# A change to a kernel

A Trainium2 kernel in raw Bass. Each change is traced through the code before it is run; then its result is given, and at the end why.

## The inputs

From the reference program:

~~~python
kernel_name = 'mk_conv_preact_d4_conv_nhwc64_r2_b68665'
~~~

The reference program's inputs, by name, type and shape:

~~~text
x: float32 [1, 256, 256, 32]
L0_conv_src_mask: int32 [1, 256]
L0_conv_norm_scale: float32 [32]
L0_conv_norm_bias: float32 [32]
L0_conv_Wl: float32 [32, 64]
L0_conv_bl: float32 [64]
L0_conv_Wr: float32 [32, 64]
L0_conv_br: float32 [64]
L0_conv_Wlg: float32 [32, 64]
L0_conv_blg: float32 [64]
L0_conv_Wrg: float32 [32, 64]
L0_conv_brg: float32 [64]
L0_conv_Wog: float32 [32, 64]
L0_conv_bog: float32 [64]
L0_conv_out_norm_scale: float32 [64]
L0_conv_out_norm_bias: float32 [64]
L0_conv_Wo: float32 [64, 32]
L0_conv_bo: float32 [32]
L1_conv_src_mask: int32 [1, 256]
L1_conv_norm_scale: float32 [32]
L1_conv_norm_bias: float32 [32]
L1_conv_Wl: float32 [32, 64]
L1_conv_bl: float32 [64]
L1_conv_Wr: float32 [32, 64]
L1_conv_br: float32 [64]
L1_conv_Wlg: float32 [32, 64]
L1_conv_blg: float32 [64]
L1_conv_Wrg: float32 [32, 64]
L1_conv_brg: float32 [64]
L1_conv_Wog: float32 [32, 64]
L1_conv_bog: float32 [64]
L1_conv_out_norm_scale: float32 [64]
L1_conv_out_norm_bias: float32 [64]
L1_conv_Wo: float32 [64, 32]
L1_conv_bo: float32 [32]
L2_conv_src_mask: int32 [1, 256]
L2_conv_norm_scale: float32 [32]
L2_conv_norm_bias: float32 [32]
L2_conv_Wl: float32 [32, 64]
L2_conv_bl: float32 [64]
L2_conv_Wr: float32 [32, 64]
L2_conv_br: float32 [64]
L2_conv_Wlg: float32 [32, 64]
L2_conv_blg: float32 [64]
L2_conv_Wrg: float32 [32, 64]
L2_conv_brg: float32 [64]
L2_conv_Wog: float32 [32, 64]
L2_conv_bog: float32 [64]
L2_conv_out_norm_scale: float32 [64]
L2_conv_out_norm_bias: float32 [64]
L2_conv_Wo: float32 [64, 32]
L2_conv_bo: float32 [32]
L3_conv_W_in: float32 [32, 128]
L3_conv_conv_w: float32 [64, 4]
L3_conv_conv_b: float32 [64]
L3_conv_W_x: float32 [64, 34]
L3_conv_W_dt: float32 [2, 64]
L3_conv_b_dt: float32 [64]
L3_conv_A_log: float32 [64, 16]
L3_conv_D_skip: float32 [64]
L3_conv_W_out: float32 [64, 32]
~~~

## The kernel

This version passes the check below. Parts that the changes do not touch are left out, as marked.

~~~python
from contextlib import ExitStack
import concourse.bass as bass
from concourse import mybir
P = 128
F32 = mybir.dt.float32
BF16 = mybir.dt.bfloat16
I32 = mybir.dt.int32
ALU = mybir.AluOpType
ACT = mybir.ActivationFunctionType
def mamba_layer(nc, shared, dt_dram, out):
    T, N = out.shape[2], out.shape[1]
    DM = 32
    D = 64
# ... lines 14 to 19 left out
    W = 2 * HALF
    DG = 8
# ... lines 22 to 25 left out
    with ExitStack() as ctx:
# ... lines 27 to 55 left out
        hs = sb("hs", [P, H_RING, W])
# ... lines 57 to 60 left out
        py = [ps(f"py{q}", [P, HALF]) for q in range(2)]
# ... lines 62 to 175 left out
        def half(q):
            return slice(q * HALF, (q + 1) * HALF)
        with nc.Block() as block:
            @block.tensor
            def _(pe):
                def pre(k, par, op):
# ... lines 182 to 200 left out
                    else:
# ... lines 202 to 204 left out
                        for n in range(2):
                            rows = slice(D * n, D * n + D)
                            nc.tensor.matmul(misc[n][:, :], w_bc[rows, b, :], act[par][rows, half(q)],
                                             start=True, stop=True).then_inc(misc_ready[n], 1)
                def sum_states(k, par, s):
                    g = S * k + s
                    q, dg = divmod(s, DG)
                    if dg == 0:
# ... lines 213 to 217 left out
                        nc.tensor.matmul(py[q][:, :], w_skip[:, :], act[par][:, half(q)], start=True, stop=False,
                                         skip_group_check=True)
# ... lines 220 to 224 left out
                def steps(k, par, s, first, last):
# ... lines 226 to 235 left out
                    for n in range(2):
                        rows = slice(D * n, D * n + D)
# ... lines 238 to 252 left out
            def _(a):
                a.preload_act_table_set("natural_log_exp_and_others")
                a.wait_ge(shared.x_in, shared.X_LOADS)
                def pre(k, par, op):
                    if op in ("xg0", "xg1"):
                        q = int(op[2])
                        rows = slice(2 * DM * q, 2 * DM * q + 2 * DM)
# ... lines 260 to 342 left out
                def steps(k, par, s, first, last):
# ... lines 344 to 356 left out
            def _(v):
                def gate(k, par, q):
# ... lines 359 to 369 left out
                def steps(k, par, s, first, last):
# ... lines 371 to 383 left out
                def post(k, par, op):
                    if op == "gate1":
                        gate(k, par, 1)
                    else:
# ... lines 388 to 390 left out
                        nc.vector.tensor_tensor(fin[:, :].rearrange("p (n t) -> p n t", n=SUB),
                                                py[1][:, :].rearrange("p (n t) -> p n t", n=SUB),
                                                xm[:, :, bass.ds(SUB * k, SUB)].rearrange("p t n -> p n t"),
                                                ALU.add).then_inc(fin_done, 1)
                schedule(v, "vector", pre, steps, post)
            @block.gpsimd
            def _(g_):
                def steps(k, par, s, first, last):
                    g = S * k + s
                    q, dg = divmod(s, DG)
                    if dg == 0:
                        g_.wait_ge(misc_used[0], use(k, f"cq{q}") + 1)
                        g_.wait_ge(misc_used[1], use(k, f"cq{q}") + 1)
                    g_.wait_ge(h_ready, g + 1)
                    nc.gpsimd.tensor_tensor(hs[:, s % H_RING, :], hs[:, s % H_RING, :], cs[q][:, :],
                                            ALU.mult).then_inc(hc_ready, 1)
                def pre(k, par, op):
# ... lines 408 to 410 left out
                    if op[:-1] == "loss":
                        g_.wait_ge(sp_act_done, k + 1)
                        nc.gpsimd.tensor_tensor(sp_v[:, cols], sp_v[:, cols], sp_u[:, cols], ALU.subtract).then_inc(sp_loss, 1)
                    elif op[:-1] == "log":
                        g_.wait_ge(sp_loss, i)
                        nc.gpsimd.tensor_tensor(dt[:, cols], dt[:, cols], sp_v[:, cols], ALU.subtract).then_inc(sp_log, 1)
                    elif op[:-1] == "dt":
                        g_.wait_ge(sp_log, i)
                        g_.wait_ge(sp_relu, k + 1)
                        nc.gpsimd.tensor_tensor(dt[:, cols], dt[:, cols], sp_x[:, cols], ALU.add).then_inc(dt_ready, 1)
                    else:
                        g_.wait_ge(dt_ready, i)
                        nc.gpsimd.tensor_tensor(dtx[par][:, cols], dt[:, cols], act[par][:, cols], ALU.mult).then_inc(dtx_ready, 1)
                schedule(g_, "gpsimd", pre, steps, lambda *_: None)
            @block.sync
            def _(sp):
                def steps(k, par, s, first, last):
# ... lines 428 to 433 left out
                    rows = dt_dram[par, q, DG * dg:DG * dg + DG, :, :].rearrange("d n c -> d (n c)")
# ... lines 435 to 440 left out
C = 32
HID = 64
BAND = 4
TAPS_B = 2 * BAND + 1
UNIT = 512
HALFROWS = 32
UNITS = 16
LAYERS = 3
TRI_W = ("w_r", "w_rg", "w_l", "w_lg", "w_og")
DIAG = HALFROWS * TAPS_B
# ... lines 451 to 454 left out
def triangle_layers(nc, w, scratch, x3, shared):
    left_dram, corner_dram, r_dram, v_dram = scratch
    T_RING, G_RING, SQ_RING, W_RING = 6, 4, 4, 3
    with ExitStack() as ctx:
# ... lines 459 to 468 left out
        gate = sb("gate", [P, G_RING, UNIT])
        sq = sb("sq", [P, SQ_RING, UNIT])
# ... lines 471 to 476 left out
        var1, var3 = sb("var1", [P, 2, 32]), sb("var3", [P, 4, 32])
        sel1, sel3 = sb("sel1", [P, 2, P]), sb("sel3", [P, 4, P])
        mats = {n: sb(n, [P, P]) for n in TRI_W}
        w_r, w_rg, w_l, w_lg, w_og = (mats[n] for n in TRI_W)
        w_o, w_ob = (sb(n, [P, 2 * C]) for n in ("w_o", "w_ob"))
        vec32, vec64, small = sb("vec32", [P, 3]), sb("vec64", [P, 7]), sb("small", [P, 14])
# ... lines 483 to 486 left out
        bank = [ctx.enter_context(nc.psum_tensor(f"t_bank{i}", [P, UNIT], F32)) for i in range(8)]
        flat = rwin[:, :, :].rearrange("p s k -> p (s k)")
        xd, sd, sl = (flat[:, 2 * DIAG * i:2 * DIAG * (i + 1)].rearrange("p (w d) -> p w d", w=2) for i in range(3))
        left = flat[:, 6 * DIAG:10 * DIAG].rearrange("p (q d) -> p q d", q=4)
# ... lines 491 to 495 left out
        def x_unit(n):
            o = BAND + n * UNIT
            return xc[:, o:o + UNIT]
        def xn_unit(n):
            return xn[:, n * UNIT:(n + 1) * UNIT]
        def first_row(n, g):
            return P * (n // UNITS) + HALFROWS * g + 2 * (n % UNITS)
        def pair(t, p):
            return t[2 * C * p:2 * C * p + 2 * C]
        A3 = list(range(2 * UNITS))
        BLOCKS1 = [list(range(8 * b, 8 * b + 8)) for b in range(4)]
        BLOCKS3 = [list(range(a, b)) for a, b in ((0, 8), (8, 14), (14, 22), (22, 28), (28, 32))]
        A3_STEP = [44 + n if n < 14 else 46 + n for n in A3]
# ... lines 509 to 522 stand in the diff
                steps[s]["left"].append(part)
            for k in range(3):
                steps[14 + k]["lt"].append(k)
            at = 0
# ... lines 527 to 537 stand in the diff
            for t, s in enumerate(where):
                steps[s]["band"].append(t)
            while not any(steps[-1].values()):
                steps.pop()
            return steps
        STEPS = plan()
        tile_step = {t: s for s, st in enumerate(STEPS) for t in st["band"]}
# ... lines 545 to 551 stand in the diff
            filled = [0] * 8
            use, at = {}, {}
            tiles, gates, squares, blocks = 0, 0, 0, 0
            release = {}
            last_tile, last_gate = {}, {}
# ... lines 557 to 559 left out
            def fill(b, key):
                filled[b] += 1
                use[key] = filled[b]
# ... lines 563 to 570 left out
            def take_gate(key):
# ... lines 572 to 574 left out
                at[key] = slot
                release[key] = last_gate.get(slot)
                last_gate[slot] = key
            def take_square(key):
                nonlocal squares
                at[key] = squares
                squares += 1
            for l in range(LAYERS):
                for b, what in ((0, "mean"), (1, "dev"), (3, "bias"), (2, "shift")):
# ... lines 584 to 592 stand in the diff
                        for i in range(2):
                            if part == 0:
                                fill(2 + i, (l, "ldiag", i))
                            elif part == 1:
                                fill(4 + i, (l, "lvar", i))
                            elif part < 4:
                                fill(2 + i, (l, "lval", part - 2, i))
                                fill(4 + i, (l, "lgate", part - 2, i))
                    for k in st["lt"]:
                        fill(1, (l, "lt", k))
                    for n in st["a3"]:
                        for p in range(2):
# ... lines 605 to 610 stand in the diff
                        for p in range(2):
                            fill(4 + p, (l, "gate", n, p))
                            take_gate((l, "sig", n, p))
                    for n in st["val1"]:
                        for p in range(2):
                            fill(2 + p, (l, "val", n, p))
                            stores[take_tile((l, "r", n, p))] += 32
                            use[l, "stored", n, p] = stores[at[l, "r", n, p]]
                        use[l, "stores", n] = tuple(stores)
                    for n in st["v1"]:
                        take_square((l, "sq1", n))
                    for n in st["v3"]:
                        for p in range(2):
# ... lines 624 to 632 stand in the diff
                    for b in st["root3"]:
                        blocks += 1
                        use[l, "root3", b] = (blocks, at[l, "sq3", BLOCKS3[b][-1], 1] + 1)
                for n in A3:
                    for p in range(2):
                        key = (l, "v", n, p)
                        loads[take_tile(key)] += 32
                        use[l, "loaded", n, p] = loads[at[key]]
                for q in range(TILES // 2):
                    slot = chunks % W_RING
                    chunks += 1
                    at[l, "chunk", q] = slot
# ... lines 645 to 650 left out
        use, at, release = numbering()
        last_chunk = TILES // 2 - 1
        full = [sem(f"full{i}") for i in range(8)]
        free = [sem(f"free{i}") for i in range(8)]
# ... lines 655 to 673 left out
        def tile_free(eng, key):
# ... lines 675 to 677 left out
            l, kind, n, p = before
            if kind == "r":
                eng.wait_ge(tile_stored[at[before]], use[l, "stored", n, p])
            else:
                eng.wait_ge(full[2], use[l, "y1", n])
        with nc.Block() as block:
            @block.sync
            def _(sp):
# ... lines 686 to 719 left out
                def store_window(l, q):
                    slot = at[l, "chunk", q]
                    t = 2 * q + 1
                    for tt in (t - 1, t):
                        sp.wait_ge(free[band_bank(tt)], use[l, "band", tt])
# ... lines 725 to 735 left out
                def store_x(n):
                    sp.wait_ge(x_done, 2 * UNITS * (LAYERS - 1) + n + 1)
                    for g in range(4):
                        row = first_row(n, g)
                        sp.dma_start(x3[:, row:row + 2, :].rearrange("c r k -> c (r k)"),
                                     x_unit(n)[C * g:C * g + C, :]).then_inc(x_stored[n // UNITS], 16)
# ... lines 742 to 745 left out
                def store_left(l, q):
                    if q == 0:
                        sp.wait_ge(free[1], use[l, "lt", 2])
# ... lines 749 to 764 left out
                def load_left(l, first):
                    if first == 0:
                        sp.wait_ge(l_stored, 16 * L_STORES * (l + 1))
                    for w_ in range(2):
                        for t in range(first, first + 3):
                            count = len(range(t, P, TAPS_B))
                            o = ((w_ * WIN_B + t) * 2 * TAPS_B + (TAPS_B - t) % TAPS_B) * HID
                            sp.dma_start(lc[t:P:TAPS_B, w_, :, :].rearrange("p d h -> p (d h)"),
                                         bass.AP(left_dram.tensor, left_dram.offset + o,
                                                 [[2 * TAPS_B * TAPS_B * HID, count], [1, TAPS_B * HID]])).then_inc(lc_loaded, 16)
                for l in range(LAYERS):
                    if l > 0:
                        sp.wait_ge(full[3], use[l - 1, "y2", 2 * UNITS - 1])
                        sp.wait_ge(free[3], use[l - 1, "y2", 2 * UNITS - 1])
                    for dst, name in layer_loads:
                        sp.dma_start(dst[tuple(slice(None) for _ in dst.shape)], w[f"l{l}_{name}"]).then_inc(w_loaded, 16)
                    for s, st in enumerate(STEPS):
# ... lines 782 to 794 left out
                        if l == LAYERS - 1:
                            if s == 60:
                                t = TILES - 1
                                sp.wait_ge(full[band_bank(t)], use[l, "band", t])
                                for dst, name in shared.weights:
                                    sp.dma_start(dst[tuple(slice(None) for _ in dst.shape)], w[name]).then_inc(shared.w_in, 16)
                            for n in st["bc3"]:
                                store_x(n)
                                if n == 15:
                                    sp.wait_ge(x_stored[0], 16 * 4 * UNITS)
# ... lines 805 to 810 left out
                sp.wait_ge(x_stored[1], 16 * 4 * UNITS)
# ... lines 812 to 815 left out
            def _(pe):
                def wait_bank(b, key):
                    if use[key] > 1:
                        pe.wait_ge(free[b], use[key] - 1)
# ... lines 820 to 859 left out
                def turn_left(l, k):
                    if k == 0:
                        pe.wait_ge(l_masked, 3 * l + 3)
                    wait_bank(1, (l, "lt", k))
# ... lines 864 to 869 left out
                def rstd_rows(l, kind, n):
                    b, i = (in_block1 if kind == "root1" else in_block3)[n]
                    pe.wait_ge(rstd_done, use[l, kind, b][0])
                    return rstd[:, use[l, kind, b][0] % 2, :], i
                def band(l, t):
# ... lines 875 to 880 left out
                    wait_bank(b, (l, "band", t))
                    for e in range(2):
                        h = 2 * j + e
                        m = nc.tensor.matmul(bank[b][:, e * COLS:(e + 1) * COLS], lwin[:, slot, LROW * h + BAND:LROW * h + BAND + P],
                                             rwin[:, slot, h * COLS:(h + 1) * COLS], start=(e == 0), stop=True, skip_group_check=True)
                    m.then_inc(full[b], 1)
                def project(l, kind, n, mat, first):
                    for p in range(2):
                        wait_bank(first + p, (l, kind, n, p))
                    for g in range(4):
                        hs = g % 2 ^ n % 2
                        m = nc.tensor.matmul(bank[first + g // 2][HID * hs:HID * hs + HID, :],
                                             mat[C * g:C * g + C, HID * (g % 2):HID * (g % 2) + HID],
# ... lines 894 to 899 stand in the diff
                pe.wait_ge(consts, 16 * len(const_loads))
                for l in range(LAYERS):
                    prepare(l)
                    pe.wait_ge(w_scaled, l + 1)
                    for st in STEPS:
# ... lines 905 to 919 stand in the diff
                        for part in st["left"]:
# ... lines 921 to 946 stand in the diff
                        for n in st["v1"]:
                            b, i = in_block1[n]
# ... lines 949 to 980 stand in the diff
                    a.dma_start(dst[tuple(slice(None) for _ in dst.shape)], w[name]).then_inc(consts, 16)
                LOGS, SIGS = "natural_log_exp_and_others", "sigmoid_and_others"
                loaded_set = [None]
                def tables(name):
# ... lines 985 to 987 left out
                def norm_root(l):
                    tables(LOGS)
                    a.wait_ge(full[1], use[l, "dev"])
                    if l == 0:
                        a.wait_ge(zeroed, 2)
                    nc.scalar.activation(gn_scale[:, :], bank[1][:, 0:1], ACT.Ln, bias=eps[:, 0:1]).then_inc(free[1], 1)
                    a.wait_ge(free[1], use[l, "dev"])
# ... lines 995 to 1009 stand in the diff
                def left_side(l, part):
                    for w_ in range(2) if part == 0 else ():
                        a.wait_ge(full[2 + w_], use[l, "ldiag", w_])
                        nc.scalar.activation(xd[:, w_, :], bank[2 + w_][:, 0:DIAG], ACT.Identity, bias=norm_b[:, 0:1])
# ... lines 1014 to 1027 left out
                def gate_free(key):
# ... lines 1029 to 1031 left out
                    l, kind, n, p = before
                    if kind == "sig":
                        a.wait_ge(free[2 + p], use[l, "val", n, p])
                    else:
                        a.wait_ge(full[3], use[l, "y2", n])
                for l in range(LAYERS):
                    norm_root(l)
                    a.wait_ge(bias_done, l + 1)
                    for st in STEPS:
# ... lines 1041 to 1044 left out
                        for n in st["a1"]:
                            a.wait_ge(full[0], use[l, "c1", n])
                            if l > 0:
                                a.wait_ge(x_done, 2 * UNITS * (l - 1) + n + 1)
                            nc.scalar.activation(xn_unit(n), bank[0][:, :], ACT.Identity, bias=norm_b[:, 0:1]).then_inc(free[0], 1)
                        for part in st["left"]:
                            left_side(l, part)
                        for k in st["lt"]:
                            d0, d1 = 4 * k, min(4 * k + 4, TAPS_B)
                            a.wait_ge(full[1], use[l, "lt", k])
                            nc.scalar.copy(left_t[:, :, d0:d1, :].rearrange("p f d h -> p d f h"),
                                           bank[1][:, 0:P * (d1 - d0)].rearrange("p (d f h) -> p d f h", f=2, h=HID)
                                           ).then_inc(free[1], 1)
                        for n in st["a3"]:
                            tables(SIGS)
                            for p in range(2):
                                q = at[l, "sq3", n, p]
# ... lines 1062 to 1067 stand in the diff
                                nc.scalar.activation(gate[:, at[key], :], bank[4 + p][:, :], ACT.Sigmoid, bias=bias[:, 4:5]).then_inc(free[4 + p], 1)
                        for n in st["gate1"]:
                            tables(SIGS)
                            for p in range(2):
                                key = (l, "sig", n, p)
# ... lines 1073 to 1079 stand in the diff
            def _(v):
                nc.vector.memset(zeros, 0.0).then_inc(zeroed, 1)
                nc.vector.memset(xc[:, 0:BAND], 0.0)
                nc.vector.memset(xc[:, BAND + 2 * HALFROWS * COLS:], 0.0)
                nc.vector.memset(eps[:, 0:1], 1e-5)
                nc.vector.memset(eps[:, 1:2], 1e-6).then_inc(zeroed, 1)
                for part in range(4):
                    v.wait_ge(x_loaded[part], 64)
                    for n in range(8 * part, 8 * part + 8):
                        m = nc.vector.bn_stats(stats[:, n, :], x_unit(n))
                m.then_inc(gn_mid, 1)
                def prepare(l):
# ... lines 1092 to 1098 left out
                    nc.vector.scalar_tensor_tensor(group_dev[:, 1:2], group_dev[:, 0:1], group_dev[:, 0:1],
                                                   mean_var[:, 1:2], ALU.mult, ALU.add).then_inc(stat_done, 1)
                    v.wait_ge(consts, 16 * len(const_loads))
                    v.wait_ge(gn_rs, l + 1)
                    nc.vector.tensor_scalar(norm_w[:, :], center32[:, :], gn_scale[:, 0:1], None, ALU.mult).then_inc(gn_out, 1)
                    v.wait_ge(w_loaded, ALL_W * (l + 1))
                    v.wait_ge(full[3], use[l, "bias"])
                    nc.vector.tensor_tensor(bias[:, :], bank[3][:, 0:5], vec64[:, 0:5], ALU.add).then_inc(free[3], 1)
                    v.wait_ge(full[2], use[l, "shift"])
                    nc.vector.tensor_scalar(norm_b[:, :], bank[2][:, 0:1], -1.0, None, ALU.mult).then_inc(free[2], 1)
# ... lines 1109 to 1114 left out
                    nc.vector.tensor_scalar(w_ob[:, :], w_o[:, :], vec64[:, 6:7], None, ALU.mult).then_inc(mask_done, 1)
                    v.wait_ge(mask_done, l + 1)
                    nc.vector.tensor_scalar(w_o[:, :], w_o[:, :], vec64[:, 5:6], None, ALU.mult).then_inc(w_scaled, 1)
                def left_side(l, part):
                    for w_ in range(2) if part == 1 else ():
                        v.wait_ge(lroot_done, 2 * l + w_ + 1)
                        nc.vector.tensor_tensor(xd[:, w_, :], xd[:, w_, :], sd[:, w_, :], ALU.mult).then_inc(lnorm_done, 1)
                    for p in range(2) if part in (2, 3) else ():
# ... lines 1123 to 1125 left out
                        nc.vector.scalar_tensor_tensor(left[:, 2 * p + w_, :], bank[2 + p][:, 0:DIAG], bias[:, 0:1], sl[:, p, :],
                                                       ALU.add, ALU.mult).then_inc(free[2 + p], 1)
# ... lines 1128 to 1132 left out
                    for again in range(2):
                        nc.vector.tensor_tensor(l4, l4, mask_rows[:, :, BAND:BAND + HALFROWS].unsqueeze(3).to_broadcast(
                            [P, 4, HALFROWS, TAPS_B]), ALU.mult).then_inc(l_masked, 1)
# ... lines 1136 to 1138 left out
                    nc.vector.tensor_tensor(l4, l4, mi, ALU.mult).then_inc(l_masked, 1)
                def band(l, t):
                    q, j = divmod(t, 2)
                    b, slot = band_bank(t), at[l, "chunk", q]
                    v.wait_ge(full[b], use[l, "band", t])
                    if j == 0 and use[l, "out", q] > 16 * chunk_dmas(q):
                        v.wait_ge(win_stored[slot], use[l, "out", q] - 16 * chunk_dmas(q))
                    nc.vector.tensor_tensor(vwin[:, slot, UNIT * j:UNIT * j + UNIT].rearrange("p (h k) -> p h k", k=COLS),
                                            bank[b][:, :].rearrange("p (h k) -> p h k", k=COLS),
                                            mask_k[:, :].unsqueeze(1).to_broadcast([P, 2, COLS]), ALU.mult).then_inc(free[b], 1)
                for l in range(LAYERS):
# ... lines 1150 to 1164 stand in the diff
                            for p in range(2):
                                slot = at[l, "v", n, p]
                                v.wait_ge(sq3_done, 4 * UNITS * l + 2 * n + p + 1)
                                v.wait_ge(free[4 + p], use[l, "og", n, p])
                                nc.vector.tensor_tensor(tile[:, slot, :], bank[p][:, :], gate[:, at[l, "open", n, p], :],
                                                        ALU.mult).then_inc(free[p], 1)
                        for n in st["val1"]:
                            for p in range(2):
                                key = (l, "r", n, p)
                                v.wait_ge(free[4 + p], use[l, "gate", n, p])
                                v.wait_ge(full[2 + p], use[l, "val", n, p])
                                tile_free(v, key)
                                nc.vector.scalar_tensor_tensor(tile[:, at[key], :], bank[2 + p][:, :], bias[:, 1:2],
# ... lines 1178 to 1187 stand in the diff
                            if n == 2 * UNITS - 1:
                                m.then_inc(gn_mid, 1)
            @block.gpsimd
            def _(g_):
                def right_stored(l, n):
                    for slot in range(T_RING):
                        if use[l, "stores", n][slot]:
                            g_.wait_ge(tile_stored[slot], use[l, "stores", n][slot])
                def load_window(l, q):
                    slot = at[l, "chunk", q]
# ... lines 1198 to 1201 left out
                    if q >= W_RING:
                        t = 2 * (q - W_RING) + 1
                        g_.wait_ge(full[band_bank(t)], use[l, "band", t])
# ... lines 1205 to 1219 left out
                def build_left(l, q):
                    slot = at[l, "chunk", q]
                    w_, hc = divmod(q, 16)
                    if q == 0:
                        g_.wait_ge(lc_loaded, 16 * LC_LOADS * (l + 1))
                        g_.wait_ge(consts, 16 * len(const_loads))
                    if q >= W_RING:
                        t = 2 * (q - W_RING) + 1
                        g_.wait_ge(full[band_bank(t)], use[l, "band", t])
                    nc.gpsimd.tensor_tensor(lwin[:, slot, :].rearrange("p (h m c) -> p h m c", h=HC, c=TAPS_B),
                                            band_mask[:, :].rearrange("p (m c) -> p m c", c=TAPS_B).unsqueeze(1).to_broadcast(
                                                [P, HC, 15, TAPS_B]),
                                            lc[:, w_, :, HC * hc:HC * hc + HC].rearrange("p c h -> p h c").unsqueeze(2).to_broadcast(
                                                [P, HC, 15, TAPS_B]), ALU.mult).then_inc(l_built, 1)
                for l in range(LAYERS):
                    for s, st in enumerate(STEPS):
                        for n in st["a1"]:
                            q = at[l, "sq1", n]
                            g_.wait_ge(free[0], use[l, "c1", n])
                            if q >= SQ_RING:
# ... lines 1240 to 1246 stand in the diff
                                load_window(l, t // 2)
                                if t < 64:
                                    build_left(l, t // 2)
def _layout(f):
# ... lines 1251 to 1267 left out
    var1, var3, sel1, sel3 = zeros(P, 2, 32), zeros(P, 4, 32), zeros(P, 2, P), zeros(P, 4, P)
    for g in range(4):
        p, half = divmod(g, 2)
        for v in range(2):
            var1[32 * g:32 * g + 32, v, 4 * v + g] = 1 / 32
# ... lines 1273 to 1279 stand in the diff
        o = f"l{layer}_"
        for dst, name in (("w_r", "Wr"), ("w_rg", "Wrg"), ("w_l", "Wl"), ("w_lg", "Wlg"), ("w_og", "Wog")):
            a[o + dst] = np.tile(two_blocks(k(name)), (2, 1))
        a[o + "w_o"] = two_blocks(k("Wo"))
        a[o + "vec32"] = np.tile(np.stack([k("norm_scale"), k("norm_bias"), k("bo")], 1), (4, 1))
# ... lines 1285 to 1289 left out
        rows = np.stack([np.stack([padded[128 * w_ + 64 * p + 32 * half:][:HALFROWS + 2 * BAND]
# ... lines 1291 to 1330 left out
        self.weights, at = [], 0
# ... lines 1332 to 1345 left out
def kernel(**inputs):
# ... lines 1347 to 1359 left out
    dt_dram = nc.dram_tensor("dt_rows", (2, 2, 64, 2, 512), F32, kind="Internal").ap()
# ... lines 1361 to 1363 left out
~~~

## The check

Each version is built for the chip and then run in the instruction-level simulator with its race detector on. The run must end, and the outputs must be finite and agree with the reference within bounds. A version can fail by a data race, a semaphore race, a deadlock, NaN or inf, wrong values, a read of memory that it has not written, or a refusal by the build. The simulator fills memory that was never written with NaN and refuses most reads of bytes that still belong to an earlier tile. The race detector takes semaphore waits and drains, with what follows from them, as order. Queue order serves between TensorE's matmuls and transposes, except in the row-tile case below; on another engine it does not order a compute instruction's write after an earlier compute instruction's read, whatever the distance. It also counts as data races, when nothing orders them, two engines on one PSUM bank and 32-partition quadrant, reads included; two matmuls from different row tiles of one tiling mode into one bank and quadrant; and two Pool instructions in which different Q7 cores both read or both write the same 16 partitions, the cores being counted from each operand's start partition. A wait on an engine's compute instruction covers its earlier compute instructions. Most reads of SBUF or PSUM bytes last written under another tensor's name are refused, padding included.

## Change 1, to the kernel above

~~~diff
--- before.py
+++ after.py
@@ -509,14 +509,18 @@
         in_block1 = {n: (b, i) for b, blk in enumerate(BLOCKS1) for i, n in enumerate(blk)}
         in_block3 = {n: (b, i) for b, blk in enumerate(BLOCKS3) for i, n in enumerate(blk)}
         TILES = 68
-        KINDS = ("lt", "bc1", "bc3", "a1", "left", "a3", "gate1", "val1", "v1", "v3", "root1", "root3", "band")
+        KINDS = ("lt", "bc1", "bc3", "a1", "left", "a3", "gate1", "val1", "v1", "v3", "y1", "y2", "root1", "root3", "band")
         def plan():
             steps = [{k: [] for k in KINDS} for _ in range(90)]
             for n in A3:
-                for kind, lag in (("a1", 0), ("v1", 1), ("bc1", 10), ("gate1", 11), ("val1", 12)):
+                for kind, lag in (("a1", 0), ("gate1", 11), ("val1", 12)):
                     steps[n + lag][kind].append(n)
+                steps[n // 2 * 2 + 10]["bc1"].append(n)
+                steps[n // 4 * 4 + 4]["v1"].append(n)
                 steps[A3_STEP[n]]["a3"].append(n)
-                steps[A3_STEP[n] + 1]["v3"].append(n)
+                steps[A3_STEP[n // 2 * 2 + 1] + 1]["v3"].append(n)
+                steps[A3_STEP[n] + 1]["y1"].append(n)
+                steps[A3_STEP[n + 1] + 1 if n + 1 in A3 else A3_STEP[n] + 2]["y2"].append(n)
             for b, blk in enumerate(BLOCKS1):
                 steps[blk[-1] + 2]["root1"].append(b)
             for part, s in enumerate((1, 2, 10, 11, 12)):
@@ -527,11 +531,10 @@
             for b, blk in enumerate(BLOCKS3):
                 root = A3_STEP[blk[-1]] + 2
                 steps[root]["root3"].append(b)
-                at = max(at, root + 1)
-                for n in blk:
-                    steps[at]["bc3"].append(n)
-                    if at < 78 or len(steps[at]["bc3"]) == 2:
-                        at += 1
+                at = max(at, root)
+                for n in blk[::2]:
+                    steps[at]["bc3"] += [n, n + 1]
+                    at += 2 if at < 78 else 1
             per_step = [2] * 4 + [3] * 8
             where = [s for k, s in zip(per_step, range(29, 41)) for _ in range(k)]
             where += [45 + t // 3 for t in range(32)] + [56, 56, 57, 57]
@@ -545,7 +548,11 @@
         def band_bank(t):
             st = STEPS[tile_step[t]]
             j = st["band"].index(t)
-            return (1, 7, 1)[j] if tile_step[t] < A3_STEP[0] else (7, 2, 3)[j]
+            return (1, 7, 0)[j] if tile_step[t] < A3_STEP[0] else (7, 2, 3)[j]
+        def bc1_bank(n):
+            return (7, 1 if n < 22 else 0)[n % 2]
+        def bc3_bank(n):
+            return (7, 3)[n % 2]
         def chunk_dmas(q):
             return 1 if q < 32 else 8
         def numbering():
@@ -584,9 +591,7 @@
                     fill(b, (l, what))
                 for st in STEPS:
                     for n in st["bc1"]:
-                        fill(7, (l, "bc1", n))
-                    for n in st["bc3"]:
-                        fill(7, (l, "bc3", n))
+                        fill(bc1_bank(n), (l, "bc1", n))
                     for n in st["a1"]:
                         fill(0, (l, "c1", n))
                     for part in st["left"]:
@@ -605,6 +610,10 @@
                             fill(p, (l, "c3", n, p))
                             fill(4 + p, (l, "og", n, p))
                             take_gate((l, "open", n, p))
+                    for n in st["y1"]:
+                        fill(2, (l, "y1", n))
+                    for n in st["y2"]:
+                        fill(3, (l, "y2", n))
                     for t in st["band"][:1 if st["val1"] else 2]:
                         fill(band_bank(t), (l, "band", t))
                     for n in st["gate1"]:
@@ -624,9 +633,8 @@
                             take_square((l, "sq3", n, p))
                     for t in st["band"][1 if st["val1"] else 2:]:
                         fill(band_bank(t), (l, "band", t))
-                    for n in st["v3"]:
-                        fill(2, (l, "y1", n))
-                        fill(3, (l, "y2", n))
+                    for n in st["bc3"]:
+                        fill(bc3_bank(n), (l, "bc3", n))
                     for b in st["root1"]:
                         blocks += 1
                         use[l, "root1", b] = (blocks, at[l, "sq1", BLOCKS1[b][-1]] + 1)
@@ -894,6 +902,13 @@
                                              xn_unit(n)[C * g:C * g + C, :], start=True, stop=True, skip_group_check=True)
                         if g % 2 == 1:
                             m.then_inc(full[first + g // 2], 1)
+                def output(b, n, mat, halves):
+                    for p in range(2):
+                        for hs in range(2):
+                            g = 2 * p + (hs ^ n % 2)
+                            m = nc.tensor.matmul(bank[b][C * g:C * g + C, :], mat[HID * hs:HID * hs + HID, C * hs:C * hs + C],
+                                                 halves[p][HID * hs:HID * hs + HID, :], start=True, stop=True, skip_group_check=True)
+                    return m
                 def first_square(l, kind, b):
                     if use[l, kind, b][0] > 1:
                         pe.wait_ge(log_done, use[l, kind, b][0] - 1)
@@ -905,15 +920,10 @@
                         for n in st["bc1"]:
                             rows, i = rstd_rows(l, "root1", n)
                             cg = 32 * (i % 4)
-                            wait_bank(7, (l, "bc1", n))
-                            nc.tensor.matmul(bank[7][:, :], sel1[cg:cg + 32, i // 4, :], rows[cg:cg + 32, :],
-                                             start=True, stop=True).then_inc(full[7], 1)
-                        for n in st["bc3"]:
-                            rows, i = rstd_rows(l, "root3", n)
-                            cg = 64 * (i % 2)
-                            wait_bank(7, (l, "bc3", n))
-                            nc.tensor.matmul(bank[7][:, :], sel3[cg:cg + 64, i // 2, :], rows[cg:cg + 64, :],
-                                             start=True, stop=True).then_inc(full[7], 1)
+                            b = bc1_bank(n)
+                            wait_bank(b, (l, "bc1", n))
+                            nc.tensor.matmul(bank[b][:, :], sel1[cg:cg + 32, i // 4, :], rows[cg:cg + 32, :],
+                                             start=True, stop=True).then_inc(full[b], 1)
                         for n in st["a1"]:
                             wait_bank(0, (l, "c1", n))
                             nc.tensor.matmul(bank[0][:, :], norm_w[:, :], x_unit(n), start=True, stop=True).then_inc(full[0], 1)
@@ -921,26 +931,43 @@
                             left_side(l, part)
                         for k in st["lt"]:
                             turn_left(l, k)
+                        for n in st["v3"]:
+                            b, i = in_block3[n]
+                            if i == 0:
+                                first_square(l, "root3", b)
+                            if n % 2 == 0:
+                                pe.wait_ge(sq3_done, 4 * UNITS * l + 2 * n + 4)
+                            for p in range(2):
+                                cg = 64 * (i % 2) + 32 * p
+                                nc.tensor.matmul(bank[6][cg:cg + 32, :], var3[:, i // 2, :], sq[:, at[l, "sq3", n, p] % SQ_RING, :],
+                                                 start=(i < 2), stop=True, skip_group_check=True).then_inc(var_done, 1)
                         for n in st["a3"]:
+                            project(l, "og", n, w_og, 4)
                             for p in range(2):
                                 wait_bank(p, (l, "c3", n, p))
                             for p in range(2):
                                 slot = at[l, "v", n, p]
                                 pe.wait_ge(tile_loaded[slot], use[l, "loaded", n, p])
                                 for hs in range(2):
-                                    o = HID * (hs ^ p)
+                                    o = HID * (hs ^ p ^ n % 2)
                                     m = nc.tensor.matmul(bank[p][o:o + HID, :], center64[HID * hs:HID * hs + HID, HID * hs:HID * hs + HID],
                                                          tile[HID * hs:HID * hs + HID, slot, :], start=True, stop=True, skip_group_check=True)
                                 m.then_inc(full[p], 1)
+                        for n in st["y1"]:
+                            wait_bank(2, (l, "y1", n))
                             for p in range(2):
-                                wait_bank(4 + p, (l, "og", n, p))
-                            for p in range(2):
-                                nc.tensor.matmul(bank[4 + p][:, :], pair(w_og, p), pair(xn_unit(n), p), start=True, stop=True).then_inc(full[4 + p], 1)
+                                pe.wait_ge(free[p], use[l, "c3", n, p])
+                        for n in st["y2"]:
+                            wait_bank(3, (l, "y2", n))
+                        for n in st["y1"]:
+                            output(2, n, w_o, [tile[:, at[l, "v", n, p], :] for p in range(2)]).then_inc(full[2], 1)
+                        for n in st["y2"]:
+                            output(3, n, w_ob, [gate[:, at[l, "open", n, p], :] for p in range(2)]).then_inc(full[3], 1)
                         split = 1 if st["val1"] else 2
                         for t in st["band"][:split]:
                             band(l, t)
                         for n in st["gate1"]:
-                            pe.wait_ge(free[7], use[l, "bc1", n])
+                            pe.wait_ge(free[bc1_bank(n)], use[l, "bc1", n])
                             project(l, "gate", n, w_rg, 4)
                         for n in st["val1"]:
                             project(l, "val", n, w_r, 2)
@@ -949,32 +976,19 @@
                             cg = 32 * (i % 4)
                             if i == 0:
                                 first_square(l, "root1", b)
-                            pe.wait_ge(sq1_done, 2 * UNITS * l + n + 1)
+                            if n % 4 == 0:
+                                pe.wait_ge(sq1_done, 2 * UNITS * l + n + 4)
                             nc.tensor.matmul(bank[6][cg:cg + 32, :], var1[:, i // 4, :], sq[:, at[l, "sq1", n] % SQ_RING, :],
                                              start=(i < 4), stop=True, skip_group_check=True).then_inc(var_done, 1)
-                        for n in st["v3"]:
-                            b, i = in_block3[n]
-                            if i == 0:
-                                first_square(l, "root3", b)
-                            for p in range(2):
-                                cg = 64 * (i % 2) + 32 * p
-                                pe.wait_ge(sq3_done, 4 * UNITS * l + 2 * n + p + 1)
-                                nc.tensor.matmul(bank[6][cg:cg + 32, :], var3[:, i // 2, :], sq[:, at[l, "sq3", n, p] % SQ_RING, :],
-                                                 start=(i < 2), stop=True, skip_group_check=True).then_inc(var_done, 1)
                         for t in st["band"][split:]:
                             band(l, t)
-                        for n in st["v3"]:
-                            wait_bank(2, (l, "y1", n))
-                            for p in range(2):
-                                pe.wait_ge(free[p], use[l, "c3", n, p])
-                                m = nc.tensor.matmul(bank[2][HID * p:HID * p + HID, :], w_o[:, :], tile[:, at[l, "v", n, p], :],
-                                                     start=True, stop=True, skip_group_check=True)
-                            m.then_inc(full[2], 1)
-                            wait_bank(3, (l, "y2", n))
-                            for p in range(2):
-                                m = nc.tensor.matmul(bank[3][HID * p:HID * p + HID, :], w_ob[:, :], gate[:, at[l, "open", n, p], :],
-                                                     start=True, stop=True, skip_group_check=True)
-                            m.then_inc(full[3], 1)
+                        for n in st["bc3"]:
+                            rows, i = rstd_rows(l, "root3", n)
+                            cg = 64 * (i % 2)
+                            b = bc3_bank(n)
+                            wait_bank(b, (l, "bc3", n))
+                            nc.tensor.matmul(bank[b][:, :], sel3[cg:cg + 64, i // 2, :], rows[cg:cg + 64, :],
+                                             start=True, stop=True).then_inc(full[b], 1)
             @block.scalar
             def _(a):
                 for dst, name in const_loads:
@@ -995,15 +1009,16 @@
                     nc.scalar.activation(gn_scale[:, :], gn_scale[:, :], ACT.Exp, scale=-0.5).then_inc(gn_rs, 1)
                 last_bc = {}
                 for l in range(LAYERS):
-                    for kind, bc, blocks in (("root1", "bc1", BLOCKS1), ("root3", "bc3", BLOCKS3)):
+                    for kind, bc, blocks, bc_bank in (("root1", "bc1", BLOCKS1, bc1_bank), ("root3", "bc3", BLOCKS3, bc3_bank)):
                         for b, blk in enumerate(blocks):
-                            last_bc[use[l, kind, b][0]] = use[l, bc, blk[-1]]
+                            last_bc[use[l, kind, b][0]] = bc_bank(blk[-1]), use[l, bc, blk[-1]]
                 def root(l, kind, b, rows):
                     k, squares = use[l, kind, b]
                     tables(LOGS)
                     a.wait_ge(var_done, squares)
                     if k > 2:
-                        a.wait_ge(full[7], last_bc[k - 2])
+                        b_, count = last_bc[k - 2]
+                        a.wait_ge(full[b_], count)
                     nc.scalar.activation(rstd[0:rows, k % 2, :], bank[6][0:rows, :], ACT.Ln, bias=eps[0:rows, 1:2]).then_inc(log_done, 1)
                     a.wait_ge(log_done, k)
                     nc.scalar.activation(rstd[0:rows, k % 2, :], rstd[0:rows, k % 2, :], ACT.Exp, scale=-0.5).then_inc(rstd_done, 1)
@@ -1062,6 +1077,7 @@
                                 a.wait_ge(full[p], use[l, "c3", n, p])
                                 a.wait_ge(var_done, q - SQ_RING + 1)
                                 nc.scalar.activation(sq[:, q % SQ_RING, :], bank[p][:, :], ACT.Square).then_inc(sq3_done, 1)
+                            for p in range(2):
                                 key = (l, "open", n, p)
                                 a.wait_ge(full[4 + p], use[l, "og", n, p])
                                 gate_free(key)
@@ -1073,7 +1089,7 @@
                                 a.wait_ge(full[4 + p], use[l, "gate", n, p])
                                 gate_free(key)
                                 nc.scalar.activation(gate[:, at[key], :], bank[4 + p][:, :], ACT.Sigmoid, bias=bias[:, 3:4]).then_inc(free[4 + p], 1)
-                        for n in st["v3"]:
+                        for n in st["y1"]:
                             a.wait_ge(full[2], use[l, "y1", n])
                             nc.scalar.copy(xn_unit(n), bank[2][:, :]).then_inc(free[2], 1)
             @block.vector
@@ -1150,15 +1166,16 @@
                     prepare(l)
                     for s, st in enumerate(STEPS):
                         for n in st["bc1"]:
-                            v.wait_ge(full[7], use[l, "bc1", n])
-                            nc.vector.tensor_tensor(xn_unit(n), xn_unit(n), bank[7][:, :], ALU.mult).then_inc(free[7], 1)
-                        for n in st["bc3"]:
-                            v.wait_ge(full[7], use[l, "bc3", n])
-                            v.wait_ge(free[2], use[l, "y1", n])
-                            nc.vector.tensor_tensor(xn_unit(n), xn_unit(n), bank[7][:, :], ALU.mult).then_inc(free[7], 1)
+                            b = bc1_bank(n)
+                            v.wait_ge(full[b], use[l, "bc1", n])
+                            nc.vector.tensor_tensor(xn_unit(n), xn_unit(n), bank[b][:, :], ALU.mult).then_inc(free[b], 1)
                         for part in st["left"]:
                             left_side(l, part)
-                        split = 1 if st["val1"] else 2
+                        for n in st["y2"]:
+                            v.wait_ge(full[3], use[l, "y2", n])
+                            nc.vector.scalar_tensor_tensor(x_unit(n), bank[3][:, :], vec32[:, 2:3], x_unit(n),
+                                                           ALU.add, ALU.add).then_inc(free[3], 1)
+                        split = 1
                         for t in st["band"][:split]:
                             band(l, t)
                         for n in st["a3"]:
@@ -1178,10 +1195,11 @@
                                                                gate[:, at[l, "sig", n, p], :], ALU.add, ALU.mult).then_inc(free[2 + p], 1)
                         for t in st["band"][split:]:
                             band(l, t)
-                        for n in st["v3"]:
-                            v.wait_ge(full[3], use[l, "y2", n])
-                            nc.vector.scalar_tensor_tensor(x_unit(n), bank[3][:, :], vec32[:, 2:3], x_unit(n),
-                                                           ALU.add, ALU.add).then_inc(free[3], 1)
+                        for n in st["bc3"]:
+                            b = bc3_bank(n)
+                            v.wait_ge(full[b], use[l, "bc3", n])
+                            v.wait_ge(free[2], use[l, "y1", n])
+                            nc.vector.tensor_tensor(xn_unit(n), xn_unit(n), bank[b][:, :], ALU.mult).then_inc(free[b], 1)
                         for n in (STEPS[s - 1]["bc3"] if s else []) + (st["bc3"] if s == len(STEPS) - 1 else []):
                             v.wait_ge(x_done, 2 * UNITS * l + n + 1)
                             m = nc.vector.bn_stats(stats[:, n, :], x_unit(n))
@@ -1240,7 +1258,7 @@
                                 g_.wait_ge(var_done, q - SQ_RING + 1)
                             nc.gpsimd.tensor_tensor(sq[:, q % SQ_RING, :], xn_unit(n), xn_unit(n), ALU.mult).then_inc(sq1_done, 1)
                         for n in st["bc3"]:
-                            g_.wait_ge(free[7], use[l, "bc3", n])
+                            g_.wait_ge(free[bc3_bank(n)], use[l, "bc3", n])
                             nc.gpsimd.tensor_tensor(x_unit(n), x_unit(n), xn_unit(n), ALU.add).then_inc(x_done, 1)
                         for t in STEPS[s + 2]["band"] if s + 2 < len(STEPS) else ():
                             if t % 2 == 0:
@@ -1273,7 +1291,8 @@
             sel1[4 * v + g::32, v, 32 * g:32 * g + 32] = 1
         for v in range(4):
             var3[64 * half:64 * half + 64, v, 4 * v + half] = 1 / 64
-            sel3[32 * p + 4 * v + half::64, v, 32 * g:32 * g + 32] = 1
+            for odd in range(2):
+                sel3[64 * odd + 32 * p + 4 * v + (half ^ odd), v, 32 * g:32 * g + 32] = 1
     a["var1"], a["var3"], a["sel1"], a["sel3"] = var1, var3, sel1, sel3
     for layer in range(3):
         k = lambda n: f[f"L{layer}_conv_{n}"]
~~~

### Trace

1. Hunks in order.
- KINDS/plan: v1 goes out in fours, bc1 and bc3 in pairs, v3 in pairs, and y1 and y2 become kinds of their own.
- band_bank: the early third band moves to bank 0. bc1_bank gives 7 or 1/0; bc3_bank gives 7 or 3.
- numbering: fills for bc1, y1, y2 and bc3 move.
- PE: new `output`, og through `project`, c3 half `o` with `n % 2`, v3 first, bc3 last.
- ACT: `last_bc` holds (bank, count), squares precede gates, and the copy loops over y1.
- DVE: y2 moves up, split is 1, bc3 moves to the end.
- Pool: waits on `free[bc3_bank(n)]`.
- Host: sel3 rows.

2. Plan by hand. a3 of n is at 44+n, from n=14 at 46+n (n=14 at 60, n=31 at 77). v1 of 0..3 is at step 4 and of 28..31 at step 32. root1 is at 9, 17, 25, 33. bc1 of 0,1 is at 10, of 8,9 at 18, of 30,31 at 40. v3 of 0,1 is at 46, of 12,13 at 58, of 14,15 at 62, of 30,31 at 78. y1 is one step after a3. y2 of 0 is at 46, 12 at 58, 13 at 61, 31 at 79.
bc3 runs as follows. Block 0: root 53, pairs at 53, 55, 57, 59. Block 1: root 59, pairs at 61, 63, 65. Block 2: root 69, pairs at 69, 71, 73, 75. Block 3: root 75, pairs at 77, 79, 80. Block 4: root 79, pairs at 81, 82. All block starts (0, 8, 14, 22, 28) and sizes are even, so `n + 1` stays in its block, and step 82 is within the 90.

3. Do fill counts match PE issue order per bank? PE per step: bc1, a1, left, lt, v3, a3, y1/y2, band[:split], gate1, val1, v1, rest of band, bc3.
- Bank 7: bc1, band, bc3 in both lists.
- Bank 1: bc1, lt, c3, band. At step 14, bc1 of 5 comes before lt 0 in both.
- Bank 0: the last c1 is at step 31, the first bc1 there (n=23) at 32, the third band from 33, c3 from 44.
- Bank 2, from step 44 on: y1, band j=1. Bank 3, from step 44 on: y2, band j=2, bc3.
The numbering has the same order. Each printed fill carries a `wait_bank` of `use[key] - 1`, so one fill is outstanding per bank, and a count on `free[b]` cannot be met by another engine's increment.

4. Do the square rings hang? Pool's square of n=4 has q=4 and waits `var_done` ≥ 1. PE's v1 at step 4 waits `sq1_done` ≥ n+4 = 4, which Pool supplies with n=0..3. Clear. For sq3, n=2 (a3 step 46) waits for the v3 of n=0. PE issues that at the head of step 46 after `sq3_done` ≥ 4, met by ACT at steps 44 and 45. The last pair, at 78, needs 2*30+4 = 64 per layer, which is the layer's total.

5. bank 6 and rstd. v3 of n=8 at step 54 needs the log of root3 block 0 (53); n=14 at 62 needs root 59; n=22 at 70 needs root 69; n=28 at 76 needs root 75. rstd slots: root at 69 waits bc3 of n=7 (59); at 75, n=13 (65); at 79, n=21 (75). Each block's last n is odd, and `last_bc` takes its bank: 1 or 0 for bc1, 3 for bc3. `full[b]` is raised by PE only, and that wait covers the block's earlier broadcasts. bc3 of step 53 closes the PE step. Its root needs nothing of PE later than var_done of PE step 52, so no circle arises there.

6. Gate ring of 4 with y2 two steps late: can ACT block PE? At a3 of n, ACT's `gate_free` waits `full[3]` of y2 n-2. In that same step PE issues og n, c3 n, then y1 n-1 and y2 n-2. Those wait for `free[p]` of c3 n-1, `wait_bank(2)` and `wait_bank(3)`, all supplied by ACT and DVE one step earlier. og n waits for ACT's sigmoid of n-1. So ACT n depends on PE n, which depends on DVE and ACT n-1: a chain. Across the gap, n=15 at 61 waits y2 of 13, also at 61, and n=14 at 60 waits y2 of 12 at 58.
DVE's read of the old gate precedes its overwrite: DVE raises `free[p]`, PE waits for it before y1, y2 follows, and ACT waits for that.

7. DVE with split 1: y2, band[0], a3, band[1:], bc3. PE's band[1] in bank 2 waits for ACT's y1 copy of the same step, which follows ACT's a3, which needs y2 already issued on PE. Bank 3's band waits for DVE's y2, now ahead of it. bc3 waits for that band's free, which DVE gives before its bc3. No circle.

8. Halves. `project` puts g at half `g % 2 ^ n % 2` of bank 4+p. The old c3 sent v half hs to hs^p beside an og half holding g = 2p+half, so that v half holds g%2 = hs^p. The new place `hs ^ p ^ n % 2` matches. `output` takes half hs to group g = 2p + (hs ^ n%2), correct for the tile and for the gate. `w_o[64*hs:, 32*hs:]` is the diagonal block of `two_blocks`.
var3 leaves half hs in row 64(i%2)+32p+4v+hs. sel3 sets row 64*odd+32p+4v+(half^odd) to columns 32g; i%2 equals n%2 since blocks start even. Values agree.

9. Is `output` legal and free of row-tile conflicts? Operands are [64,32] and [64,512], both starting at 64*hs, and the output starts at 32g within one bank. The four matmuls take four different quadrants. At the next n the row tile of a quadrant flips, but `wait_bank(2)`/`wait_bank(3)` put ACT's or DVE's free between them. In the Trainium skill's PSUM account zero regions are per bank and quadrant, so `start=True` in one quadrant leaves the others alone. c3 with flipped halves is closed the same way by `wait_bank(p)`.

10. SBUF accesses. `xn_unit(n)` is overwritten by ACT after `full[2]` of y1 n, which covers og's earlier read on PE. DVE's bc3 waits `free[2]` of y1. `x_unit(n)` is written by DVE at y2, then by Pool after `free[bc3_bank(n)]`: y2 of 13 at 61 against bc3 at 65, and 31 at 79 against 82. The wait on DVE's bc3 covers its earlier y2. bn_stats follows `x_done` and ends on n=31 in the last step, 82. Weight reloads wait on y2 of 31, which is later than y1 of 31 and the last og.

11. SP in the last layer: `store_x` now blocks at step 53 on work ending step 53. DVE's step-53 band t=26 needs chunk 10 (t=21, step 52) stored. The step that issues that store lies in left-out lines 782 to 794, which precede `store_x`; a store two steps behind would block, but nothing printed shows one. PE `prepare` with bank 3's new last user is also left out.

12. Weighing: no fault follows from the printed lines. The riskiest new access is `output` into banks 2 and 3 with row tiles swapping by parity, closed by `wait_bank(2, (l, "y1", n))` and `wait_bank(3, (l, "y2", n))`. What remains is a hang on SP from the tighter bc3. The forecast is a pass.

Verdict before the run: it passes the check (chance of passing: 79 in 100).

### Result

The version passed the check. It also gave the right result on a Trainium2 chip.

## Why change 1 passed

A near version deadlocked:

~~~text
DeadlockException: Deadlock detected!
simulate(): machine quiescent with 20 timeline(s) still parked — deadlock:
  core 0 I-11246: parked on SemWait { wait: SyncWait { sync_type: semaphore, id: 154, ant_name: Some("t_sq3_done"), wait_mode: sem_ge_imm, wait_value: Some(47), wait_reg: None }, receive_overhead_ns: 11 }
  core 0 I-13608: parked on SemWait { wait: SyncWait { sync_type: semaphore, id: 117, ant_name: Some("t_free7"), wait_mode: sem_ge_imm, wait_value: Some(49), wait_reg: None }, receive_overhead_ns: 35 }
[cut]
~~~

From that version to this one:

~~~diff
--- before.py
+++ after.py
@@ -1010,7 +1010,7 @@
                 last_bc = {}
                 for l in range(LAYERS):
-                    for kind, bc, blocks in (("root1", "bc1", BLOCKS1), ("root3", "bc3", BLOCKS3)):
+                    for kind, bc, blocks, bc_bank in (("root1", "bc1", BLOCKS1, bc1_bank), ("root3", "bc3", BLOCKS3, bc3_bank)):
                         for b, blk in enumerate(blocks):
-                            last_bc[use[l, kind, b][0]] = use[l, bc, blk[-1]]
+                            last_bc[use[l, kind, b][0]] = bc_bank(blk[-1]), use[l, bc, blk[-1]]
                 def root(l, kind, b, rows):
                     k, squares = use[l, kind, b]
@@ -1018,5 +1018,6 @@
                     a.wait_ge(var_done, squares)
                     if k > 2:
-                        a.wait_ge(full[7], last_bc[k - 2])
+                        b_, count = last_bc[k - 2]
+                        a.wait_ge(full[b_], count)
                     nc.scalar.activation(rstd[0:rows, k % 2, :], bank[6][0:rows, :], ACT.Ln, bias=eps[0:rows, 1:2]).then_inc(log_done, 1)
                     a.wait_ge(log_done, k)
~~~

The fragile place is reuse of the two `rstd` slots. Each block's last broadcast is now for an odd `n`, so it fills bank 1, 0 or 3, never bank 7. `last_bc` must therefore carry the bank with the count, and `a.wait_ge(full[b_], count)` waits on the semaphore which that count numbers.

The near version kept `full[7]` with a bare count. In layer 0, root3 at step 69 is k=7 and waits for the bc3 of n=7, bank 3's fill 63 (1 bias, 2 `lval`, 1 `ldiag`, 32 val, 13 y2, 10 bands, 4 bc3). Bank 7 then has 48 fills (16 bc1, 25 bands, 7 bc3). Fill 49 is bc3 of n=14, which needs that very root.

The message fits. `t_sq3_done` at 47 is DVE's a3 for n=23, step 69, lacking ACT's square; `t_free7` at 49 is likely Pool waiting for bc3 of n=14. ACT's own park is not in the printed lines, so its place is likely. Earlier roots got through: step 59 needed 45, which bc3 of n=6 supplies.

The rule, from the code: a fill count is valid only against the semaphore of its own bank.

The trace in hindsight. Step 5 decided it: it saw that each block's last n is odd, that `last_bc` takes its bank, and that root 69 waits for bc3 of n=7. It did not work out what `full[7]` would have done.

Step 11 has the wrong tile and chunk numbers at "DVE's step-53 band t=26 needs chunk 10 (t=21, step 52) stored". The first 32 entries of `where` are the early steps, so step 53 holds tiles 56 to 58. The 26 and 21 are indices into the late entries, so they stand for tiles 58 and 53. Tile 58 opens chunk 29 and needs chunk 26, whose last tile, 53, is at step 52: the steps that the trace named are right, its tile and chunk numbers are not.

The same step's doubt about SP's store order, like `prepare`, rested on left-out lines; the pass settles both for this version. Step 12 named the `output` row tiles as riskiest, while the near run broke at the `rstd` reuse wait.

To carry over. When a change spreads one kind of fill over several PSUM banks with per-bank counts, check that every saved count is waited on with the semaphore of the bank it was counted in, including waits kept in tables such as `last_bc`.
